# A change to a kernel

A Trainium2 kernel in raw Bass. Each change is traced through the code before it is run; then its result is given, and at the end why.

## The inputs

From the reference program:

~~~python
kernel_name = 'mk_xattn_ffn_d1_seqx_r4_9cdcb7'
~~~

The reference program's inputs, by name, type and shape:

~~~text
x: float32 [16, 128, 1024]
ctx_4096: float32 [16, 128, 1024]
L0_ffn_gate_codes: int32 [2752, 1024]
L0_ffn_gate_scales: float32 [2752, 16]
L0_ffn_up_codes: int32 [2752, 1024]
L0_ffn_up_scales: float32 [2752, 16]
L0_ffn_down_codes: int32 [1024, 2752]
L0_ffn_down_scales: float32 [1024, 43]
~~~

## The kernel

This version passes the check below. Parts that the changes do not touch are left out, as marked.

~~~python
from contextlib import ExitStack
import concourse.bass as bass
from concourse import mybir
F32 = mybir.dt.float32
F32R = mybir.dt.float32r
I32 = mybir.dt.int32
BF16 = mybir.dt.bfloat16
ALU = mybir.AluOpType
ACT = mybir.ActivationFunctionType
AX = mybir.AxisListType
P = 128
HEADS = 8
BLOCK = 64
EPS = 1e-5
WIDE = 512
XS = 4
LR = 4
# ... lines 18 to 26 left out
        self.slot, self.round = j % 2, p * (XS // 2) + j // 2
class Steps:
    def __init__(self, sem):
        self.sem, self.base, self.local = sem, 0, 0
# ... lines 31 to 34 left out
    def enter(self, p, per, first=0):
        start = self.base + self.local - first * per
        self.base, self.local, self.start, self.per = p * per + start, 0, start, per
    def leave(self, end):
        assert self.local == self.per, (self.local, self.per)
        self.base, self.local = self.start + end * self.per, 0
def wait(eng, sem, value):
    if not (isinstance(value, int) and value <= 0):
        eng.wait_ge(sem, value)
def xattn_ffn(nc, x, ctx, gu_codes, gu_scales, d_codes, d_scales, out):
    B, C, N = x.shape
    T = B * C
    GU = gu_codes.shape[0]
    KT = d_codes.shape[0]
    HT = N // P
    TB = T // WIDE
    TT = T // P
    HALF = P // 2
    QT = WIDE // P
    FULL = KT - 1
    ITEM = HT * P
# ... lines 56 to 58 left out
    x1_dram = nc.dram_tensor("x1_scratch", (B, P, N), F32).ap()
    wd_dram = nc.dram_tensor("wd_scratch", (KT, P, N), F32).ap()
    inter_dram = nc.dram_tensor("inter_scratch", (TT, P, KT, P), F32).ap()
    with ExitStack() as st:
        def sb(name, shape, dt):
            return st.enter_context(nc.sbuf_tensor(name, shape, dt))
        def sem(name):
            return st.enter_context(nc.semaphore(name))
        with nc.sbuf_tensor("early1", [P, 2 * HT * T], F32) as early1, nc.sbuf_tensor("early2", [P, 8 * ITEM], F32) as early2:
            pass
        R1 = sb("R1", [P, 2 * HT * T], F32R)
        R2 = sb("R2", [P, 8 * ITEM], F32R)
        F = sb("F", [P, 15 * N], F32)
# ... lines 72 to 93 left out
        banks = [st.enter_context(nc.psum_tensor(f"bank{i}", [P, 2, WIDE], F32)) for i in range(4)]
        xh, xl = [R1[:, :].rearrange("p (b q t n) -> p b q t n", b=TB, q=2, t=HT)[:, :, q] for q in range(2)]
        wgu = R2[:, :].rearrange("p (s q g n) -> p s q g n", s=2, q=2, g=2)
        def f(i, n=1):
            return F[:, i * N:(i + n) * N]
# ... lines 99 to 110 left out
        pCtxT, pAttn, pX2T = [banks[i][:, :, :].rearrange("p a n -> p (a n)") for i in (0, 2, 3)]
        pRdenT, pExpkT = pAttn, pCtxT
        pDen = banks[1][:, 0, 0:HT * HEADS]
        pKV = banks[1][:, 1, 0:P]
        SLICES = B // XS
        SL = N // SLICES
        assert 4 * N <= 2 * HT * WIDE and 7 * 2 * SL + SL <= 4 * ITEM
        at0 = 3 * 2 * HT * WIDE
        fcodes = early1[:, at0:at0 + 2 * N].bitcast(I32).rearrange("p (i n) -> p i n", i=2)
        fscales = early1[:, at0 + 2 * N:at0 + 4 * N].rearrange("p (i n) -> p i n", i=2)
# ... lines 121 to 143 stand in the diff
        x1_free = [sem(f"x1_free{s}") for s in range(2)]
        veps_ready, veps2_ready = sem("veps_ready"), sem("veps2_ready")
        mv_ready, rstd_ready, nmr_ready = sem("mv_ready"), sem("rstd_ready"), sem("nmr_ready")
        mv2_ready, rstd2_ready, nmr2_ready = sem("mv2_ready"), sem("rstd2_ready"), sem("nmr2_ready")
# ... lines 148 to 161 left out
        w_ready, wh_ready, wl_ready = sem("w_ready"), sem("wh_ready"), sem("wl_ready")
        wd_stored = [sem(f"wd_stored{s}") for s in range(2)]
        gate_done, up_done, silu_ready = sem("gate_done"), sem("up_done"), sem("silu_ready")
# ... lines 165 to 185 stand in the diff
            return Batch(p, k - d)
        def mixer(engine, turn, stages):
            for k in range(XS):
                turn(0, k)
            with engine.Fori(0, LOOPS) as p:
                for k in range(XS, 2 * XS):
                    turn(p, k)
            for k in range(XS, XS + stages - 1):
                turn(LOOPS, k)
        def tokens_of(v, b):
            cols = slice(b.xslot * P, (b.xslot + 1) * P)
            if isinstance(b.n, int):
                return v[:, b.xround, :, cols]
# ... lines 199 to 206 left out
        def _(sp):
            def load_codes(slot, src):
                sp.dma_start(codes[slot], src).then_inc(codes_in[slot], 16)
            def load_scales(slot, src):
                sp.dma_start(scales[slot], src.unsqueeze(1).to_broadcast([2, BLOCK, ITEM])).then_inc(scales_in[slot], 16)
            def at(a, i):
                return a[i] if isinstance(i, int) else a[bass.ds(i, 1)].rearrange("o p n -> (o p) n")
            def load_item(n, slot, cod, scl, i):
                wait(sp, code7_ready, n - 1)
                load_codes(slot, at(cod, i))
                wait(sp, w_ready, n - 1)
                load_scales(slot, at(scl, i))
            def load_x(b):
                sp.dma_start(xs[b.xslot], at(x, b.n)).then_inc(x_in[b.xslot], 16)
            def load_ctx(b):
                sp.dma_start(cs[b.slot], at(ctx, b.n)).then_inc(ctx_in[b.slot], 16)
# ... lines 223 to 238 left out
            for i in range(2):
                sp.dma_start(fscales[:, i, :], gu_scales[i].unsqueeze(1).to_broadcast([2, BLOCK, ITEM])).then_inc(fscales_in, 16)
# ... lines 241 to 252 left out
            def store_block(c, tb, rows=None):
                s = tb % 2
                sp.wait_ge(blocks_done, c * TB + tb + 1 + TB)
                if rows is None:
                    dst = inter_dram[tb * QT:(tb + 1) * QT, :, bass.ds(c, 1), :].rearrange("q p o n -> p (q o) n")
                    sp.dma_start(dst, inter[s].rearrange("p (q n) -> p q n", q=QT)).then_inc(inter_stored[s], 16)
                    return
                for a in range(2):
                    dst = inter_dram[tb * QT:(tb + 1) * QT, a * HALF:(a + 1) * HALF, c, :].rearrange("q p n -> p q n")
                    sp.dma_start(dst, inter[s][0:HALF, :].rearrange("p (q n) -> p q n", q=QT)).then_inc(inter_stored[s], 16)
            def store_wd(c, par):
                sp.wait_ge(w_ready, c * 3 + 3)
                sp.dma_start(at(wd_dram, c), w[par]).then_inc(wd_stored[par], 16)
            with sp.Fori(0, PAIRS) as p:
                for j in range(2):
# ... lines 268 to 271 left out
                    store_block(c, 0)
                    load_item(n + 3, 1 - j, d_codes, d_scales, c + 1)
                    store_block(c, 1)
# ... lines 275 to 360 stand in the diff
            m = [own.mark(nc.gpsimd.memset(a, v)) for a, v in
                 ((ident[:, :], 0.0), (headmask[:, :], 1.0), (headsel[:, :], 1.0), (halfneg[:, :], -0.5), (one[:, :], 1.0), (eps[:, :], EPS))]
            pool.wait_ge(pool_step, m[-1])
            nc.gpsimd.affine_select(out=ident[:, :], in_=ident[:, :], compare_op=ALU.not_equal, fill=1.0, base=0,
                                    pattern=[[-1, P]], channel_multiplier=1).then_inc(consts_ready, 1)
            D = P // HEADS
            for a, cols in ((headmask[:, :].rearrange("p (h d) -> p h d", h=HEADS), D), (headsel[:, :].unsqueeze(2), 1)):
                k = own.mark(nc.gpsimd.affine_select(out=a, in_=a, compare_op=ALU.is_ge, fill=0.0, base=0,
                                                     pattern=[[-D, HEADS], [0, cols]], channel_multiplier=1))
                pool.wait_ge(pool_step, k)
                nc.gpsimd.affine_select(out=a, in_=a, compare_op=ALU.is_ge, fill=0.0, base=D - 1,
                                        pattern=[[D, HEADS], [0, cols]], channel_multiplier=-1).then_inc(consts_ready, 1)
            def inverse_root(mv_ready, n, dst, mid, src, mid_ready, ready):
                pool.wait_ge(mv_ready, n + 1)
                nc.gpsimd.tensor_tensor(mid, src, eps[:, :], ALU.add).then_inc(mid_ready, 1)
                pool.wait_ge(mid_ready, n + 1)
                nc.gpsimd.tensor_tensor(dst, mid, halfneg[:, :], ALU.pow).then_inc(ready, 1)
            def mixer_turn(p, k):
                a, b, c = batch(p, k, 0), batch(p, k, 3), batch(p, k, 1)
                g, j = slice_at(p, k)
                if a:
                    wait(pool, expq_ready, a.n)
                    inverse_root(mv_ready, a.n, rstd[:, :], veps[:, :], mv[:, 1:2], veps_ready, rstd_ready)
                if g is not None and j == XS - 1:
                    pool.wait_ge(fmerged, g * 6 + 6)
                    wait(pool, fwh_ready, g)
                    nc.gpsimd.tensor_tensor(fw, fhigh, flow, ALU.add).then_inc(fsum_ready, 1)
                if b:
                    wait(pool, x2_ready, b.n)
# ... lines 390 to 394 left out
                if j == 0 and not (isinstance(p, int) and p * XS + k == 0):
                    h = p + k // XS - 1
                    pool.wait_ge(fwh_ready, h + 1)
                    nc.gpsimd.tensor_tensor(columns(wgu[:, 0, 1], h), fw, columns(wgu[:, 0, 0], h).bitcast(F32),
                                            ALU.subtract).then_inc(fwl_ready, 1)
                if c:
                    pool.wait_ge(rden_ready, c.n + 1)
                    wait(pool, rden_turned, c.n)
                    nc.gpsimd.tensor_tensor(rdenw.rearrange("p (t d) -> p t d", d=D),
                                            rden[:, :].unsqueeze(2).to_broadcast([P, HT * HEADS, D]),
# ... lines 405 to 410 stand in the diff
                if q < LR:
                    wait(act, lines_merged, (n - 1) * 6 + [4, 4, 5, 6][q])
                else:
# ... lines 414 to 419 left out
        def _(act):
            def hi_of(n, s, c, g, par):
                act.wait_ge(w_ready, n + 1)
                wait(act, up_done, (c - 1) * TB)
                nc.scalar.activation(wgu[:, par, 0, g], w[s], ACT.Copy).then_inc(wh_ready, 1)
            def flines_of(g, qs):
# ... lines 426 to 429 left out
                for q in qs:
                    wait(act, fmerged, (g - 1) * 6 + [4, 4, 5, 6][q] if q < LR else g * 6 + [1, 1, 2, 3][q - LR])
                    slope, offset = LINES[q]
                    nc.scalar.activation(flines[q % LR], fcode7, ACT.Copy, bias=offset, scale=slope).then_inc(fline_ready, 1)
            def mixer_turn(p, k):
                a, b, c = batch(p, k, 0), batch(p, k, 3), batch(p, k, 2)
                g, j = slice_at(p, k)
                if a:
                    act.wait_ge(nmr_ready, a.n + 1)
                    wait(act, attn_done, a.n - 1)
                    nc.scalar.activation(expq[a.slot], xs[a.xslot], ACT.Exp, bias=nmr[:, :], scale=rstd[:, :]).then_inc(expq_ready, 1)
                    act.wait_ge(kmax_ready, a.n + 1)
                    wait(act, expk_turned, a.n)
                    wait(act, rksum_ready, a.n)
# ... lines 444 to 464 left out
            def silu_of(c, tb):
                act.wait_ge(gate_done, c * TB + tb + 1)
                act.wait_ge(blocks_done, c * TB + tb - 1 + TB)
                nc.scalar.activation(silu[tb % 2], banks[tb][:, 0, :], ACT.Silu).then_inc(silu_ready, 1)
# ... lines 469 to 490 left out
            c = FULL - 1
# ... lines 492 to 494 left out
            hi_of(NI - 2, 1, FULL, 0, 1)
# ... lines 496 to 499 left out
            def last_block(tb):
                s = tb % 2
                act.wait_ge(gate_done, FULL * TB + tb + 1)
                act.wait_ge(blocks_done, FULL * TB + tb - 1 + TB)
# ... lines 504 to 546 stand in the diff
            def after(token):
                dve.wait_ge(dve_step, token)
            for i in range(TB):
                nc.vector.memset(credit[:, i:i + 1], 0.0).then_inc(blocks_done, 1)
            for s in range(2):
                nc.vector.memset(credit[:, TB + s:TB + s + 1], 0.0).then_inc(x1_free[s], 16)
            def centre(s, uses):
                dve.wait_ge(codes_in[s], uses)
                nc.vector.tensor_scalar(code7[s], codes[s], CENTRE, None, ALU.subtract).then_inc(code7_ready, 1)
            def merge(n, s, uses, middle=None, w_free=None):
                at = lambda q: lines[q % LR]
                vt = nc.vector
                dve.wait_ge(line_ready, n * 8 + 2)
                vt.scalar_tensor_tensor(low, at(0), 0.0, at(1), ALU.min, ALU.min).then_inc(lines_merged, 1)
                for q in (2, 3):
                    dve.wait_ge(line_ready, n * 8 + q + 1)
                    dve.wait_ge(lines_merged, n * 6 + q - 1)
                    vt.tensor_tensor(low, low, at(q), ALU.min).then_inc(lines_merged, 1)
# ... lines 565 to 567 left out
                vt.tensor_tensor(high, at(4), at(5), ALU.max).then_inc(lines_merged, 1)
                for q in (6, 7):
                    dve.wait_ge(line_ready, n * 8 + q + 1)
                    dve.wait_ge(lines_merged, n * 6 + q - 2)
                    vt.tensor_tensor(high, high, at(q), ALU.max).then_inc(lines_merged, 1)
# ... lines 573 to 576 left out
                dve.wait_ge(scales_in[s], uses)
                vt.tensor_tensor(w[s], w[s], scales[s], ALU.mult).then_inc(w_ready, 1)
            def lo_of(m, s, g, par):
                dve.wait_ge(wh_ready, m + 1)
                nc.vector.tensor_tensor(wgu[:, par, 1, g], w[s], wgu[:, par, 0, g].bitcast(F32), ALU.subtract).then_inc(wl_ready, 1)
# ... lines 582 to 589 left out
            def fmerge(g, j, i):
                if g is None or j not in (1, 2):
                    return
                dst, op = (flow, ALU.min) if j == 1 else (fhigh, ALU.max)
# ... lines 594 to 651 left out
            def chunk_pair(p):
                for j in range(2):
                    c = p * 2 + j
                    n = p * 6 + 2 + 3 * j
                    def uses(i):
# ... lines 657 to 686 left out
            lo_of(2 * FULL, 1, 0, 1)
            block_out(c, 1)
            merge(NI - 1, 0, loads(NI - 1), None, (wd_stored[0], 16 * (FULL // 2 + 1)))
            block_out(c, 2)
            block_out(c, 3)
            def last_block(tb):
                s = tb % 2
# ... lines 694 to 749 stand in the diff
                for t in range(HT):
                    i = pe.transpose(dst[:, t * P:(t + 1) * P], src[:, t * P:(t + 1) * P], ident[:, :])
                return i
            def mixer_turn(p, k):
                a, b, c = [batch(p, k, i) for i in range(3)]
                if a:
                    pe.wait_ge(ctx_in[a.slot], (a.round + 1) * 16)
                    wait(pe, expkT_ready, a.n)
                    turn_tiles(pCtxT, cs[a.slot]).then_inc(ctx_turned, 1)
                if b:
                    pe.wait_ge(rdenw_ready, b.n + 1)
                    wait(pe, x1_ready, b.n)
                    turn_tiles(pRdenT, rdenw).then_inc(rden_turned, 1)
                if a:
                    pe.wait_ge(expq_ready, a.n + 1)
                    wait(pe, rden_ready, a.n)
# ... lines 766 to 779 left out
                if a:
                    pe.wait_ge(expkT_ready, a.n + 1)
                    wait(pe, kvs_ready, a.n)
# ... lines 783 to 792 left out
            def products(dst, par, g, tb):
                for t in range(HT):
                    hi, lo = (wgu[:, par, q, g, t * P:(t + 1) * P] for q in range(2))
# ... lines 796 to 799 left out
            def gate(c, par, tb):
                pe.wait_ge(blocks_done, c * TB + tb + 1)
                if tb == 0:
                    pe.wait_ge(wl_ready, c * 2 + 1)
                products(banks[tb][:, 0, :], par, 0, tb).then_inc(gate_done, 1)
            def up(c, par, tb):
                if tb == 0:
                    pe.wait_ge(wl_ready, c * 2 + 2)
                products(banks[tb][:, 1, :], par, 1, tb).then_inc(up_done, 1)
# ... lines 809 to 823 left out
            with pe.Fori(0, PAIRS) as p:
                for j in range(2):
                    chunk(p * 2 + (1 + j), 1 - j)
            for tb in range(TB):
# ... lines 828 to 873 stand in the diff
    import concourse.bacc as bacc
    from concourse.bass_utils import run_bass_kernel_spmd as run
    x, ctx = np.ascontiguousarray(x), np.ascontiguousarray(ctx_4096)
    I, H = L0_ffn_gate_codes.shape
    full, half = I // P, I % P
    def turned(codes, scales, a, b):
        c = np.asarray(codes)[a:b].T.reshape(H // P, P, b - a).transpose(1, 0, 2)
        s = np.asarray(scales)[a:b].T.reshape(H // P, 2, b - a).transpose(1, 0, 2)
# ... lines 882 to 892 left out
    dc, ds = np.asarray(L0_ffn_down_codes).T, np.asarray(L0_ffn_down_scales).T
# ... lines 894 to 906 left out
~~~

## The check

Each version is built for the chip and then run in the instruction-level simulator with its race detector on. The run must end, and the outputs must be finite and agree with the reference within bounds. A version can fail by a data race, a semaphore race, a deadlock, NaN or inf, wrong values, a read of memory that it has not written, or a refusal by the build. The simulator fills memory that was never written with NaN and refuses most reads of bytes that still belong to an earlier tile.

## Change 1, to the kernel above

~~~diff
--- before.py
+++ after.py
@@ -121,23 +121,35 @@
         small = [early2[:, 4 * ITEM + i * 2 * SL:4 * ITEM + (i + 1) * 2 * SL].rearrange("p (i n) -> p i n", i=2) for i in range(7)]
         flines, flow, fhigh, fw = small[0:LR], small[LR], small[LR + 1], small[LR + 2]
         fcode7 = early2[:, 4 * ITEM + 14 * SL:4 * ITEM + 15 * SL].bitcast(BF16).rearrange("p (i n) -> p i n", i=2)
-        HW = KT * WIDE
-        IT = KT * P
-        wdh, wdl = [R1[:, 0:2 * HW].rearrange("p (k q n) -> p k q n", k=KT, q=2)[:, :, q] for q in range(2)]
-        WB = 2 * HT * WIDE // (2 * WIDE)
-        ih = [R2[:, 0:IT], R1[:, 2 * HW:2 * HW + IT]]
-        il = [R1[:, 2 * HW + IT:2 * HW + 2 * IT], R1[:, 2 * HW + 2 * IT:2 * HW + 3 * IT]]
-        FS = 15
-        rest = [IT, IT + WIDE, 5 * ITEM, 5 * ITEM + WIDE, 7 * ITEM, 7 * ITEM + WIDE, 4 * ITEM]
-        stage = [F[:, k * WIDE:(k + 1) * WIDE] for k in range(FS)] + \
-                [R2[:, a:a + WIDE].bitcast(F32) for a in rest]
-        it = [F[:, FS * WIDE + s * IT:FS * WIDE + (s + 1) * IT] for s in range(2)]
-        free = FS * WIDE + 2 * IT
-        xo = [F[:, free + s * WIDE:free + (s + 1) * WIDE] for s in range(2)]
-        yo = [F[:, free + (2 + s) * WIDE:free + (3 + s) * WIDE] for s in range(2)]
-        assert 2 * HW + 3 * IT <= 2 * HT * T and IT + 2 * WIDE <= 4 * ITEM and FS + len(rest) == KT
-        assert free >= 13 * N and free + 4 * WIDE <= 15 * N and IT <= 4 * ITEM
-        GROUPS = [(0, 4), (4, 8), (8, 12), (12, FS), (FS, FS + 2), (FS + 2, FS + 4), (FS + 4, FS + 6), (FS + 6, KT)]
+        NR = FULL // 4
+        NM = TT // 2
+        NG = NR * NM
+        KW = 4 * NR
+        assert FULL == KW + 1 and KT == KW + 2 and NM >= 8 and 2 * NM * N == HT * T
+        HALF_X = HT * T
+        yacc = early1[:, HALF_X:].rearrange("p (m t n) -> p m t n", m=NM, t=2)
+        wform = [[R1[:, (2 * i + q) * N:(2 * i + q + 1) * N].rearrange("p (k n) -> p k n", k=2) for q in range(2)] for i in range(7)]
+        sform = [R1[:, (14 + q) * N:(15 + q) * N] for q in range(2)]
+        AB = 6 * P
+        aform = [[R2[:, (2 * b + q) * AB:(2 * b + q + 1) * AB] for q in range(2)] for b in range(2)]
+        restw = [[R2[:, 4 * AB + (2 * k + q) * N:4 * AB + (2 * k + q + 1) * N] for q in range(2)] for k in range(2)]
+        resti = R2[:, 4 * AB + 4 * N:4 * AB + 4 * N + 6 * P].rearrange("p (t k n) -> p t k n", t=2, k=3)
+        assert 16 * N == HALF_X and 4 * AB + 4 * N + 6 * P <= 8 * ITEM and 4 * AB <= 4 * ITEM
+        stage = [f(0), f(1)]
+        base = f(2, 4).rearrange("p (k n) -> p k n", k=4)
+        B21, B22, B11, B12 = [base[:, k:k + 2, h * WIDE:(h + 1) * WIDE] for k in (0, 2) for h in range(2)]
+        T1, T2, T3, T4 = [f(6 + i).rearrange("p (k n) -> p k n", k=2) for i in range(4)]
+        wsource = [B11, B21, T3, T2, B22, T1, T4]
+        BK = 2 * P
+        blocks = [[stage[b][:, i * BK:(i + 1) * BK] for i in range(4)] for b in range(2)]
+        stemp = f(10)
+        S1, S2, S3, S4 = [stemp[:, i * BK:(i + 1) * BK] for i in range(4)]
+        snap_a, snap_q, snap_u2, snap_u4 = [F[:, 11 * N + i * WIDE:11 * N + (i + 1) * WIDE] for i in range(4)]
+        restw_in_f = [f(13), f(14)]
+        irest = [f(13 + b)[:, 0:4 * P].rearrange("p (t k n) -> p t k n", t=2, k=2) for b in range(2)]
+        bankX = [banks[0][:, 1, :], banks[1][:, 0, :]]
+        bankW, bankQ, bankY, bankV, bankZ = banks[1][:, 1, :], banks[2][:, 1, :], banks[3][:, 1, :], banks[0][:, 0, :], banks[2][:, 0, :]
+        POOL_SLOTS = (4, 6)
         consts_ready = sem("consts_ready")
         x_in = [sem(f"x_in{s}") for s in range(XS)]
         ctx_in = [sem(f"ctx_in{s}") for s in range(2)]
@@ -165,21 +177,24 @@
         blocks_done = sem("blocks_done")
         up_copied = sem("up_copied")
         inter_stored = [sem(f"inter_stored{s}") for s in range(2)]
-        stage_in = [sem(f"stage_in{g}") for g in range(len(GROUPS))]
-        wdh_ready, wdl_ready = sem("wdh_ready"), sem("wdl_ready")
-        inter_in = [sem(f"inter_in{s}") for s in range(2)]
-        late_in = [sem(f"late_in{s}") for s in range(2)]
-        x1_in = [sem(f"x1_in{s}") for s in range(2)]
-        ih_ready, il_ready = sem("ih_ready"), sem("il_ready")
-        ih_first, il_first = sem("ih_first"), sem("il_first")
-        down_step, y_ready = sem("down_step"), sem("y_ready")
-        y_stored = [sem(f"y_stored{s}") for s in range(2)]
+        stage_in = [sem(f"stage_in{b}") for b in range(2)]
+        base_in, restw_in = sem("base_in"), sem("restw_in")
+        irest_in = [sem(f"irest_in{b}") for b in range(2)]
+        y_in = [sem(f"y_in{m}") for m in range(NM)]
+        ha_ready, la_ready, hs_ready, ls_ready = sem("ha_ready"), sem("la_ready"), sem("hs_ready"), sem("ls_ready")
+        s_step, s_ready, t_ready = sem("s_step"), sem("s_ready"), sem("t_ready")
+        hw_ready, lw_ready, lwp_ready = sem("hw_ready"), sem("lw_ready"), sem("lwp_ready")
+        hrw_ready, lrw_ready, hr_ready, lr_ready = sem("hrw_ready"), sem("lrw_ready"), sem("hr_ready"), sem("lr_ready")
+        product_done, rest_done, z_done = sem("product_done"), sem("rest_done"), sem("z_done")
+        a_ready, q_ready, u2_ready, u4_ready = sem("a_ready"), sem("q_ready"), sem("u2_ready"), sem("u4_ready")
+        a_added, q_added, u2_added, u4_added = sem("a_added"), sem("q_added"), sem("u2_added"), sem("u4_added")
+        y11_done, y12_done, y21_done, y22_done, z_added = [sem(n) for n in ("y11_done", "y12_done", "y21_done", "y22_done", "z_added")]
+        y_stored = sem("y_stored")
         dve_step = sem("dve_step")
         pool_step = sem("pool_step")
         NCONST = 3
         LOOPS = B // XS - 1
         PAIRS = FULL // 2
-        TILES = 2 * TT
         def batch(p, k, d):
             if isinstance(p, int) and not 0 <= p * XS + k - d < B:
                 return None
@@ -275,86 +290,81 @@
                     load_item(n + 4, j, gu_codes, gu_scales, c * 2 + 4)
                     store_block(c, 2)
                     store_block(c, 3)
-            def load_stage(half, g):
-                a, b = GROUPS[g]
-                src = wd_dram[a:b, :, half * WIDE:(half + 1) * WIDE].rearrange("k p n -> p k n")
-                if a < FS:
-                    dst = F[:, a * WIDE:b * WIDE].rearrange("p (k n) -> p k n", n=WIDE)
-                else:
-                    r = rest[a - FS]
-                    dst = R2[:, r:r + (b - a) * WIDE].bitcast(F32).rearrange("p (k n) -> p k n", n=WIDE)
-                sp.dma_start(dst, src).then_inc(stage_in[g], 16)
-            def load_tile(t, slot, half, cols=(0, KT)):
-                g = t + half * TT
-                wait(sp, il_ready, g - 1)
-                a, b = cols
-                dst = it[slot][:, a * P:b * P].rearrange("p (k n) -> p k n", n=P)
-                src = inter_dram[t] if isinstance(t, int) else \
-                    inter_dram[bass.ds(t, 1)].rearrange("o p k n -> (o p) k n")
-                sp.dma_start(dst, src[:, a:b, :]).then_inc(inter_in[slot], 16)
+            def load_stage(g):
+                r, m = g // NM, g % NM
+                for q in range(2):
+                    sp.wait_ge(inter_stored[q], 32 * (4 * r + 4))
+                wait(sp, la_ready, g - 1)
+                sp.dma_start(stage[g % 2].rearrange("p (t k n) -> p t k n", t=2, k=4),
+                             inter_dram[2 * m:2 * m + 2, :, 4 * r:4 * r + 4, :].rearrange("t p k n -> p t k n")).then_inc(stage_in[g % 2], 16)
+            def load_base(r):
+                for q in range(2):
+                    sp.wait_ge(wd_stored[q], 16 * (2 * r + 2))
+                wait(sp, lw_ready, 5 * r)
+                wait(sp, lwp_ready, 2 * r)
+                wait(sp, t_ready, 4 * r)
+                sp.dma_start(base, wd_dram[4 * r:4 * r + 4].rearrange("k p n -> p k n")).then_inc(base_in, 16)
+            def load_y(m):
+                sp.dma_start(yacc[:, m], x1_dram[2 * m:2 * m + 2].rearrange("t p n -> p t n")).then_inc(y_in[m], 16)
             c = FULL - 1
             load_item(NI - 1, 0, d_codes, d_scales, KT - 1)
             store_wd(c, c % 2)
             store_block(c, 0)
             store_block(c, 1)
             sp.wait_ge(code7_ready, NI)
-            sp.wait_ge(wd_stored[0], 16 * (FULL // 2 + 1))
-            sp.wait_ge(wd_stored[1], 16 * (FULL // 2))
-            load_stage(0, 0)
+            load_stage(0)
+            load_stage(1)
             sp.wait_ge(w_ready, NI)
             sp.dma_start(wd_dram[KT - 1], w[0]).then_inc(wd_stored[0], 16)
-            load_stage(0, 1)
+            load_base(0)
             store_block(c, 2)
-            load_stage(0, 2)
-            sp.wait_ge(wd_stored[0], 16 * (FULL // 2 + 2))
-            for s in range(2):
-                sp.wait_ge(inter_stored[s], 16 * 2 * FS)
-            load_tile(0, 0, 0, (0, FS))
             store_block(c, 3)
-            load_stage(0, 3)
             store_block(FULL, 0, HALF)
-            load_tile(1, 1, 0, (0, FS))
             store_block(FULL, 1, HALF)
-            sp.wait_ge(up_done, FULL * TB)
-            load_stage(0, 4)
-            load_stage(0, 5)
+            sp.wait_ge(gate_done, FULL * TB + 3)
+            for m in range(NM // 2):
+                load_y(m)
             store_block(FULL, 2, HALF)
-            load_stage(0, 6)
+            sp.wait_ge(gate_done, FULL * TB + 4)
+            for m in range(NM // 2, NM):
+                load_y(m)
             store_block(FULL, 3, HALF)
-            sp.wait_ge(gate_done, TB * KT)
-            load_stage(0, 7)
-            for s in range(2):
-                sp.wait_ge(inter_stored[s], 16 * (2 * FULL + 4))
-            for t in range(2):
-                sp.dma_start(it[t][:, FS * P:].rearrange("p (k n) -> p k n", n=P),
-                             inter_dram[t, :, FS:, :]).then_inc(late_in[t], 16)
-            def load_x1(t, slot, half):
-                sp.dma_start(xo[slot], at(x1_dram, t)[:, half * WIDE:(half + 1) * WIDE]).then_inc(x1_in[slot], 16)
-            def store_y(t, slot, half):
-                sp.wait_ge(y_ready, t + half * TT + 1)
-                sp.dma_start(at(out, t)[:, half * WIDE:(half + 1) * WIDE], yo[slot]).then_inc(y_stored[slot], 16)
-            def tile_pair(q, half):
-                for s in range(2):
-                    t = q * 2 + s
-                    load_tile(t, s, half)
-                    store_y(t - 2, s, half)
-                    load_x1(t, s, half)
-            for half in range(2):
-                for t in range(2):
-                    if half:
-                        load_tile(t, t, half)
-                        store_y(TT - 2 + t, t, half - 1)
-                    load_x1(t, t, half)
-                tile_pair(1, half)
-                if half == 0:
-                    for g in range(len(GROUPS)):
-                        load_stage(1, g)
-                with sp.Fori(2, TT // 2) as q:
-                    tile_pair(q, half)
-            for s in range(2):
-                store_y(TT - 2 + s, s, 1)
-            for s in range(2):
-                sp.wait_ge(y_stored[s], 16 * TT)
+            def load_irest(m):
+                wait(sp, lr_ready, m - 1)
+                sp.dma_start(irest[m % 2], inter_dram[2 * m:2 * m + 2, :, KW:KT, :].rearrange("t p k n -> p t k n")).then_inc(irest_in[m % 2], 16)
+            def store_y(m, t):
+                sp.dma_start(at(out, 2 * m + t), yacc[:, m, t]).then_inc(y_stored, 16)
+            def store_pair(m):
+                g = NG - NM + m
+                sp.wait_ge(y22_done, g + 1)
+                sp.wait_ge(y21_done, g + 1)
+                store_y(m, 1)
+                sp.wait_ge(y11_done, g + 1)
+                sp.wait_ge(y12_done, g + 1)
+                store_y(m, 0)
+            for g in range(NG):
+                r, m = g // NM, g % NM
+                if g + 2 < NG:
+                    load_stage(g + 2)
+                if m == 2 and r + 1 < NR:
+                    load_base(r + 1)
+                if r == NR - 2 and m == 3:
+                    for q in range(2):
+                        sp.wait_ge(inter_stored[q], 16 * (2 * FULL + 4))
+                    sp.wait_ge(wd_stored[0], 16 * (FULL // 2 + 2))
+                    for k in range(2):
+                        sp.dma_start(restw_in_f[k], wd_dram[KW + k]).then_inc(restw_in, 16)
+                if r == NR - 2 and m == 6:
+                    sp.wait_ge(lrw_ready, 2)
+                    load_irest(0)
+                    load_irest(1)
+                if r == NR - 1:
+                    if m + 2 < NM:
+                        load_irest(m + 2)
+                    if m:
+                        store_pair(m - 1)
+            store_pair(NM - 1)
+            sp.wait_ge(y_stored, 16 * TT)
         @block.gpsimd
         def _(pool):
             own = Steps(pool_step)
@@ -405,6 +415,35 @@
                                             one[:, :].unsqueeze(2).to_broadcast([P, HT * HEADS, D]),
                                             ALU.mult).then_inc(rdenw_ready, 1)
             mixer(pool, mixer_turn, 4)
+            def add(out, term):
+                return nc.gpsimd.tensor_tensor(out, out, term, ALU.add)
+            def add_u4(g):
+                pool.wait_ge(u4_ready, g + 1)
+                add(yacc[:, g % NM, 0, WIDE:], snap_u4).then_inc(u4_added, 1)
+            def lo_w(r, i):
+                pool.wait_ge(hw_ready, 7 * r + i + 1)
+                nc.gpsimd.tensor_tensor(wform[i][1], wsource[i], wform[i][0].bitcast(F32), ALU.subtract).then_inc(lwp_ready, 1)
+            for i in POOL_SLOTS:
+                lo_w(0, i)
+            for g in range(NG):
+                r, m = g // NM, g % NM
+                if g:
+                    add_u4(g - 1)
+                if m == 0 and r:
+                    for i in POOL_SLOTS:
+                        lo_w(r, i)
+                if r == 0:
+                    pool.wait_ge(y_in[m], 16)
+                pool.wait_ge(a_ready, g + 1)
+                add(yacc[:, m, 0, 0:WIDE], snap_a).then_inc(a_added, 1)
+                pool.wait_ge(q_ready, g + 1)
+                if r == NR - 1:
+                    pool.wait_ge(z_added, m + 1)
+                add(yacc[:, m, 1, :].rearrange("p (h n) -> p h n", h=2), snap_q.unsqueeze(1).to_broadcast([P, 2, WIDE])).then_inc(q_added, 1)
+                pool.wait_ge(u2_ready, g + 1)
+                pool.wait_ge(q_added, g + 1)
+                add(yacc[:, m, 1, 0:WIDE], snap_u2).then_inc(u2_added, 1)
+            add_u4(NG - 1)
         def lines_of(act, n, s, middle=None):
             act.wait_ge(code7_ready, n + 1)
             for q in range(8):
@@ -504,43 +543,73 @@
                 nc.scalar.activation(silu[s][0:HALF, :], banks[tb][0:HALF, 0, :], ACT.Silu).then_inc(silu_ready, 1)
                 act.wait_ge(inter_stored[s], 16 * (2 * FULL + 2 * (tb // 2)))
                 nc.scalar.copy(inter[s][0:HALF, :], banks[tb][HALF:P, 0, :]).then_inc(up_copied, 1)
-            def split_weights(half, a=0, b=KT):
-                for k in range(a, b):
-                    for g, (start, _) in enumerate(GROUPS):
-                        if start == k:
-                            act.wait_ge(stage_in[g], 16 * (half + 1))
-                    if half:
-                        act.wait_ge(down_step, KT * (TT - 1) + k + 1)
-                    nc.scalar.copy(wdh[:, k, :], stage[k]).then_inc(wdh_ready, 1)
-            def split_tile(g, slot, uses):
-                act.wait_ge(inter_in[slot], uses)
-                wait(act, down_step, (g - 1) * KT)
-                nc.scalar.copy(ih[slot], it[slot]).then_inc(ih_ready, 1)
+            def hi_a(g):
+                act.wait_ge(stage_in[g % 2], 16 * (g // 2 + 1))
+                wait(act, product_done, 7 * (g - 1))
+                nc.scalar.copy(aform[g % 2][0], stage[g % 2][:, 0:AB]).then_inc(ha_ready, 1)
+            def hi_s(g):
+                act.wait_ge(s_ready, g + 1)
+                wait(act, product_done, 7 * (g - 1) + 6)
+                nc.scalar.copy(sform[0], stemp).then_inc(hs_ready, 1)
+            T_ORDER = {5: 1, 2: 2, 3: 3, 6: 4}
+            def hi_w(r, i):
+                act.wait_ge(base_in, 16 * (r + 1))
+                if i in T_ORDER:
+                    act.wait_ge(t_ready, 4 * r + T_ORDER[i])
+                if r:
+                    act.wait_ge(product_done, 7 * (r * NM - 1) + i + 1)
+                nc.scalar.copy(wform[i][0], wsource[i]).then_inc(hw_ready, 1)
+            def hi_rest(m):
+                act.wait_ge(irest_in[m % 2], 16 * (m // 2 + 1))
+                wait(act, rest_done, m)
+                nc.scalar.copy(resti[:, :, 0:2, :], irest[m % 2]).then_inc(hr_ready, 1)
+            def snapshot(dst, bank, step, g, freed, ready):
+                act.wait_ge(product_done, 7 * g + step)
+                wait(act, freed, g)
+                nc.scalar.copy(dst, bank).then_inc(ready, 1)
+            act.wait_ge(up_done, FULL * TB)
+            hi_a(0)
             last_block(0)
-            split_weights(0, 0, WB // 2)
+            for i in range(4):
+                hi_w(0, i)
             last_block(1)
-            split_weights(0, WB // 2, WB + WB // 2)
+            for i in range(4, 7):
+                hi_w(0, i)
+            hi_s(0)
             last_block(2)
-            act.wait_ge(inter_in[0], 16)
-            act.wait_ge(up_done, FULL * TB)
-            nc.scalar.copy(ih[0][:, 0:FS * P], it[0][:, 0:FS * P]).then_inc(ih_first, 1)
             last_block(3)
-            split_weights(0, WB + WB // 2, FS)
-            act.wait_ge(inter_in[1], 16)
-            nc.scalar.copy(ih[1][:, 0:FS * P], it[1][:, 0:FS * P]).then_inc(ih_first, 1)
-            split_weights(0, FS, KT)
-            for t in range(2):
-                act.wait_ge(late_in[t], 16)
-                nc.scalar.copy(ih[t][:, FS * P:], it[t][:, FS * P:]).then_inc(ih_ready, 1)
-            for half in range(2):
-                g0, u0 = half * TT, 16 * half * TT // 2
-                if half:
-                    split_tile(g0, 0, u0 + 16)
-                    split_weights(half)
-                    split_tile(g0 + 1, 1, u0 + 16)
-                with act.Fori(0, TT // 2 - 1) as q:
-                    for s in range(2):
-                        split_tile(q * 2 + (g0 + 2 + s), s, q * 16 + (u0 + 32))
+            act.wait_ge(wd_stored[0], 16 * (FULL // 2 + 2))
+            act.wait_ge(wd_stored[1], 16 * (FULL // 2))
+            for g in range(NG):
+                r, m = g // NM, g % NM
+                turn = m == NM - 1 and r + 1 < NR
+                x = bankX[g % 2]
+                if r == NR - 1 and m + 1 < NM:
+                    hi_rest(m + 1)
+                snapshot(snap_a, x, 1, g, a_added, a_ready)
+                if turn:
+                    hi_w(r + 1, 0)
+                if g + 1 < NG:
+                    hi_a(g + 1)
+                if turn:
+                    hi_w(r + 1, 1)
+                snapshot(snap_q, bankQ, 3, g, q_added, q_ready)
+                snapshot(snap_u2, x, 4, g, u2_added, u2_ready)
+                if turn:
+                    for i in (2, 3, 4):
+                        hi_w(r + 1, i)
+                if g + 1 < NG:
+                    hi_s(g + 1)
+                snapshot(snap_u4, x, 6, g, u4_added, u4_ready)
+                if turn:
+                    for i in (5, 6):
+                        hi_w(r + 1, i)
+                if r == NR - 2 and m == 5:
+                    for k in range(2):
+                        act.wait_ge(restw_in, 32)
+                        nc.scalar.copy(restw[k][0], restw_in_f[k]).then_inc(hrw_ready, 1)
+                if r == NR - 2 and m == NM - 1:
+                    hi_rest(0)
         @block.vector
         def _(dve):
             own = Steps(dve_step)
@@ -694,56 +763,101 @@
                 dve.wait_ge(silu_ready, FULL * TB + tb + 1)
                 dve.wait_ge(up_copied, tb + 1)
                 nc.vector.tensor_tensor(inter[s][0:HALF, :], inter[s][0:HALF, :], silu[s][0:HALF, :], ALU.mult).then_inc(blocks_done, 1)
-            def split_weights(half, a=0, b=KT):
-                for k in range(a, b):
-                    dve.wait_ge(wdh_ready, half * KT + k + 1)
-                    nc.vector.tensor_tensor(wdl[:, k, :], stage[k], wdh[:, k, :].bitcast(F32), ALU.subtract).then_inc(wdl_ready, 1)
-            def lo_of_tile(slot, a=0, b=FULL):
-                cols = slice(a * P, b * P)
-                return nc.vector.tensor_tensor(il[slot][:, cols], it[slot][:, cols], ih[slot].bitcast(F32)[:, cols], ALU.subtract)
-            def lo_last(slot):
-                h = ih[slot].bitcast(F32)
-                nc.vector.tensor_tensor(ih[slot][HALF:P, FULL * P:], it[slot][HALF:P, FULL * P:], h[HALF:P, FULL * P:],
-                                        ALU.subtract).then_inc(il_ready, 1)
-            def split_tile(g, slot):
-                dve.wait_ge(ih_ready, g + 1)
-                lo_of_tile(slot)
-                lo_last(slot)
-            def tile_out(g, slot, uses):
-                dve.wait_ge(down_step, (g + 1) * KT)
-                dve.wait_ge(x1_in[slot], uses)
-                wait(dve, y_stored[slot], uses - 16)
-                nc.vector.tensor_tensor(yo[slot], xo[slot], banks[slot][:, 0, :], ALU.add).then_inc(y_ready, 1)
-            for tb, (a, b) in enumerate(((0, WB // 2), (WB // 2, WB + WB // 2), (0, 0), (WB + WB // 2, FS))):
-                last_block(tb)
-                split_weights(0, a, b)
-            for t in range(2):
-                dve.wait_ge(ih_first, t + 1)
-                lo_of_tile(t, 0, FS).then_inc(il_first, 1)
-            split_weights(0, FS, KT)
-            for half in range(2):
-                g0 = half * TT
-                if half:
-                    split_tile(g0, 0)
-                    split_weights(half)
-                    tile_out(g0 - 1, 1, 16 * (TT // 2))
-                    split_tile(g0 + 1, 1)
-                else:
-                    for t in range(2):
-                        dve.wait_ge(ih_ready, t + 1)
-                        lo_of_tile(t, FS)
-                        lo_last(t)
-                tile_out(g0, 0, 16 * (half * TT // 2 + 1))
-                split_tile(g0 + 2, 0)
-                tile_out(g0 + 1, 1, 16 * (half * TT // 2 + 1))
-                with dve.Fori(0, TT // 2 - 2) as q:
-                    for s in range(2):
-                        g = q * 2 + (g0 + 3 + s)
-                        split_tile(g, 1 - s)
-                        tile_out(g - 1, s, q * 16 + 16 * (half * TT // 2 + 2))
-                split_tile(g0 + TT - 1, 1)
-                tile_out(g0 + TT - 2, 0, 16 * (half + 1) * TT // 2)
-            tile_out(TILES - 1, 1, 16 * TT)
+            def sub(out, x, y):
+                return nc.vector.tensor_tensor(out, x, y, ALU.subtract)
+            def s_forms(g):
+                b12, b11, b22, b21 = blocks[g % 2]
+                dve.wait_ge(stage_in[g % 2], 16 * (g // 2 + 1))
+                wait(dve, ls_ready, g)
+                nc.vector.tensor_tensor(S1, b21, b22, ALU.add).then_inc(s_step, 1)
+                sub(S3, b11, b21)
+                dve.wait_ge(s_step, 2 * g + 1)
+                sub(S2, S1, b11).then_inc(s_step, 1)
+                dve.wait_ge(s_step, 2 * g + 2)
+                sub(S4, b12, S2).then_inc(s_ready, 1)
+            def lo_a(g):
+                dve.wait_ge(ha_ready, g + 1)
+                sub(aform[g % 2][1], stage[g % 2][:, 0:AB], aform[g % 2][0].bitcast(F32)).then_inc(la_ready, 1)
+            def lo_s(g):
+                dve.wait_ge(hs_ready, g + 1)
+                sub(sform[1], stemp, sform[0].bitcast(F32)).then_inc(ls_ready, 1)
+            def t_form(r, i):
+                dve.wait_ge(base_in, 16 * (r + 1))
+                if i == 3:
+                    wait(dve, lwp_ready, 2 * r)
+                if i == 2:
+                    dve.wait_ge(t_ready, 4 * r + 1)
+                if i == 3:
+                    dve.wait_ge(t_ready, 4 * r + 3)
+                out, x, y = [(T1, B12, B11), (T3, B22, B12), (T2, B22, T1), (T4, B21, T2)][i]
+                sub(out, x, y).then_inc(t_ready, 1)
+            def lo_w(r, i):
+                dve.wait_ge(hw_ready, 7 * r + i + 1)
+                sub(wform[i][1], wsource[i], wform[i][0].bitcast(F32)).then_inc(lw_ready, 1)
+            def lo_rest(m):
+                dve.wait_ge(hr_ready, m + 1)
+                src = irest[m % 2]
+                sub(resti[:, :, 2, :], src[:, :, 0, :], resti[:, :, 0, :].bitcast(F32))
+                low_half = resti[HALF:P, :, 1, :]
+                sub(low_half, src[HALF:P, :, 1, :], low_half.bitcast(F32)).then_inc(lr_ready, 1)
+            def gather(out, bank, step, g, added, done):
+                dve.wait_ge(product_done, 7 * g + step)
+                dve.wait_ge(added, g + 1)
+                nc.vector.tensor_tensor(out, bank, out, ALU.add).then_inc(done, 1)
+            def y11(g):
+                gather(yacc[:, g % NM, 0, 0:WIDE], bankW, 2, g, a_added, y11_done)
+            def late_sums(g):
+                y = yacc[:, g % NM]
+                gather(y[:, 1, 0:WIDE], bankV, 7, g, u2_added, y21_done)
+                dve.wait_ge(u4_ready, g + 1)
+                gather(y[:, 1, WIDE:], bankX[g % 2], 6, g, q_added, y22_done)
+                gather(y[:, 0, WIDE:], bankY, 5, g, u4_added, y12_done)
+            for i in range(4):
+                t_form(0, i)
+            s_forms(0)
+            lo_a(0)
+            last_block(0)
+            for i in range(4):
+                lo_w(0, i)
+            last_block(1)
+            lo_w(0, 5)
+            lo_s(0)
+            last_block(2)
+            last_block(3)
+            for g in range(NG):
+                r, m = g // NM, g % NM
+                turn = m == NM - 1 and r + 1 < NR
+                if g:
+                    lo_s(g)
+                if m == 0 and r:
+                    lo_w(r, 3)
+                    lo_w(r, 5)
+                if g:
+                    late_sums(g - 1)
+                if r == NR - 1:
+                    y22 = yacc[:, m, 1, WIDE:]
+                    dve.wait_ge(z_done, m + 1)
+                    nc.vector.tensor_tensor(y22, bankZ, y22, ALU.add).then_inc(z_added, 1)
+                if turn:
+                    lo_w(r + 1, 0)
+                if g + 1 < NG:
+                    s_forms(g + 1)
+                    lo_a(g + 1)
+                if r == NR - 1 and m + 1 < NM:
+                    lo_rest(m + 1)
+                y11(g)
+                if r + 1 < NR and 3 <= m < 7:
+                    t_form(r + 1, m - 3)
+                if turn:
+                    lo_w(r + 1, 1)
+                    lo_w(r + 1, 2)
+                if r == NR - 2 and m == 5:
+                    for k in range(2):
+                        dve.wait_ge(hrw_ready, k + 1)
+                        sub(restw[k][1], restw_in_f[k], restw[k][0].bitcast(F32)).then_inc(lrw_ready, 1)
+                if r == NR - 2 and m == NM - 1:
+                    lo_rest(0)
+            late_sums(NG - 1)
         @block.tensor
         def _(pe):
             def turn_tiles(dst, src):
@@ -828,46 +942,68 @@
                 pe.wait_ge(blocks_done, FULL * TB + tb + 1)
                 pe.wait_ge(wl_ready, GU)
                 products(banks[tb][:, 0, :], 1, 0, tb).then_inc(gate_done, 1)
-            def tile(g, slot, half, first=False, k0=0):
-                pe.wait_ge(il_ready, g + 1)
-                wait(pe, y_ready, g - 1)
-                dst = banks[slot][:, 0, :]
-                for k in range(k0, KT):
-                    if first:
-                        pe.wait_ge(wdl_ready, half * KT + k + 1)
-                    h, l = (v[slot][:, k * P:(k + 1) * P] for v in (ih, il))
-                    if k < FULL:
-                        pe.matmul(dst, h, wdh[:, k, :], start=(k == 0), stop=False)
-                        pe.matmul(dst, h, wdl[:, k, :], start=False, stop=False)
-                        i = pe.matmul(dst, l, wdh[:, k, :], start=False, stop=False)
+            DVE_SLOTS = [i for i in range(7) if i not in POOL_SLOTS]
+            def product(g, i, dst, stationary, start, onto=False):
+                r, m = g // NM, g % NM
+                if m == 0:
+                    if i in POOL_SLOTS:
+                        pe.wait_ge(lwp_ready, 2 * r + POOL_SLOTS.index(i) + 1)
                     else:
-                        pe.matmul(dst, h, wdh[:, k, :], start=False, stop=False)
-                        i = pe.matmul(dst, h, wdl[:, k, :], start=False, stop=True)
-                    i.then_inc(down_step, k0 + 1 if k == k0 else 1)
-            def first_part(t):
-                dst, h, l = banks[t][:, 0, :], ih[t], il[t]
-                pe.wait_ge(blocks_done, FULL * TB + TB + t + 1)
-                pe.wait_ge(ih_first, t + 1)
-                for k in range(FS):
-                    if t == 0:
-                        pe.wait_ge(wdl_ready, k + 1)
-                    pe.matmul(dst, h[:, k * P:(k + 1) * P], wdh[:, k, :], start=(k == 0), stop=False)
-                    pe.matmul(dst, h[:, k * P:(k + 1) * P], wdl[:, k, :], start=False, stop=False)
-                pe.wait_ge(il_first, t + 1)
-                for k in range(FS):
-                    pe.matmul(dst, l[:, k * P:(k + 1) * P], wdh[:, k, :], start=False, stop=False)
-            for t in range(2):
-                first_part(t)
-            for t in range(2):
-                tile(t, t, 0, t == 0, FS)
-            for half in range(2):
-                g0 = half * TT
-                if half:
-                    tile(g0, 0, half, True)
-                    tile(g0 + 1, 1, half)
-                with pe.Fori(0, TT // 2 - 1) as q:
-                    for s in range(2):
-                        tile(q * 2 + (g0 + 2 + s), s, half)
+                        pe.wait_ge(lw_ready, 5 * r + DVE_SLOTS.index(i) + 1)
+                wh, wl = wform[i]
+                for k in range(2):
+                    h, l = (v[:, k * P:(k + 1) * P] for v in stationary)
+                    pe.matmul(dst, h, wh[:, k, :], start=start and k == 0, stop=False, skip_group_check=onto)
+                    pe.matmul(dst, h, wl[:, k, :], start=False, stop=False, skip_group_check=onto)
+                    last = pe.matmul(dst, l, wh[:, k, :], start=False, stop=k == 1, skip_group_check=onto)
+                last.then_inc(product_done, 1)
+            def rest(dst, t, h, stop):
+                cols = slice(h * WIDE, (h + 1) * WIDE)
+                hi, both, lo = (resti[:, t, i, :] for i in range(3))
+                pe.matmul(dst, hi, restw[0][0][:, cols], start=True, stop=False)
+                pe.matmul(dst, hi, restw[0][1][:, cols], start=False, stop=False)
+                pe.matmul(dst, lo, restw[0][0][:, cols], start=False, stop=False)
+                pe.matmul(dst, both, restw[1][0][:, cols], start=False, stop=False)
+                return pe.matmul(dst, both, restw[1][1][:, cols], start=False, stop=stop)
+            for g in range(NG):
+                r, m = g // NM, g % NM
+                x = bankX[g % 2]
+                a12, a11, a22 = [[aform[g % 2][q][:, i * BK:(i + 1) * BK] for q in range(2)] for i in range(3)]
+                s1, s2, s3, s4 = [[sform[q][:, i * BK:(i + 1) * BK] for q in range(2)] for i in range(4)]
+                fresh = r < NR - 1
+                if not fresh:
+                    pe.wait_ge(lrw_ready, 2)
+                    pe.wait_ge(lr_ready, m + 1)
+                    pe.wait_ge(up_copied, TB)
+                    wait(pe, z_added, m)
+                    rest(bankZ, 1, 1, True).then_inc(z_done, 1)
+                    pe.wait_ge(y11_done, g)
+                    rest(bankW, 0, 0, False)
+                    pe.wait_ge(y21_done, g)
+                    rest(bankV, 1, 0, False)
+                    pe.wait_ge(y12_done, g)
+                    rest(bankY, 0, 1, False).then_inc(rest_done, 1)
+                pe.wait_ge(la_ready, g + 1)
+                if g == 1:
+                    pe.wait_ge(up_copied, 2)
+                wait(pe, y22_done, g - 1)
+                wait(pe, u4_ready, g - 1)
+                product(g, 0, x, a11, True)
+                wait(pe, y11_done, g)
+                product(g, 1, bankW, a12, fresh)
+                pe.wait_ge(ls_ready, g + 1)
+                wait(pe, q_ready, g)
+                product(g, 2, bankQ, s3, True)
+                pe.wait_ge(a_ready, g + 1)
+                product(g, 3, x, s2, False, True)
+                wait(pe, y12_done, g)
+                product(g, 4, bankY, s4, fresh)
+                pe.wait_ge(u2_ready, g + 1)
+                product(g, 5, x, s1, False, True)
+                if g == 0:
+                    pe.wait_ge(up_copied, 1)
+                wait(pe, y21_done, g)
+                product(g, 6, bankV, a22, fresh)
 def kernel(x, ctx_4096, L0_ffn_gate_codes, L0_ffn_gate_scales, L0_ffn_up_codes, L0_ffn_up_scales,
            L0_ffn_down_codes, L0_ffn_down_scales):
     import numpy as np
~~~

### Trace

1. Hunks.
- Buffers: `yacc` in `early1` (upper half of R1's bytes); `wform`, `sform` in lower R1; `aform`, `restw`, `resti` in R2; `stage`, `base`, T, S, `snap_*`, `irest` in F; seven PSUM half-tensors named.
- New semaphores for a Strassen down projection.
- SP: `load_stage`, `load_base`, `load_y`, `load_irest`, stores from `yacc`.
- Pool: `lo_w`, adds into `yacc`.
- ACT: hi copies, PSUM snapshots.
- DVE: S and T forms, lo parts, `gather`.
- PE: seven products per g, `rest`.

2. Sizes. The old `FS + len(rest) == KT` gives KT=22, FULL=21, NR=5, KW=20. `pCtxT` spans 2·512, so N=1024, HT=8. `16 * N == HALF_X` gives T=2048, TT=16, NM=8, TB=4, NG=40. `2*NM*N`=16384 holds; 3072+4096+768=7936 ≤ 8192; 3072 ≤ 4096. The asserts hold and no tensor grows.

3. Algebra. Stage order is (t, k): `blocks` = b12 (t0, k0-1), b11 (t0, k2-3), b22 (t1, k0-1), b21 (t1, k2-3). B21, B22 are k0-1, B11, B12 are k2-3; consistent. x runs P1, then P1+S2·T2=U2, then U2+S1·T1=U4. y11 = P1+a12·B21; y12 = U4+S4·B22; y22 = Q+U4; y21 = Q+U2+a22·(B21−T2). This is Winograd's form with the sign folded into T4. `rest` adds chunks 20 and 21 once at r=4.

4. Banks. Each half of `banks[i]` is 2 KiB, one bank. X0, X1, W, Q, Y, V, Z take seven distinct banks. The Trainium skill, "PSUM — Partial Sum Buffer", states that two engines on one bank and quadrant collide, reads included. ACT and DVE both read x after step 6: is that ordered? `dve.wait_ge(u4_ready, g + 1)` precedes the y22 gather. PE's `onto` products wait `a_ready` and `u2_ready` at g+1. Reuse of x at g waits `y22_done` g−1, which is gather g−2. Closed.

5. Banks against the last gate. `last_block` reads half 0 of each `banks[tb]`. V (`banks[0]` half 0) waits `up_copied` 1; X1 waits `up_copied` 2; Z waits TB. The copy follows the silu in ACT's FIFO queue. X0 is the up half of block 0, last read by DVE in `block_out(c, 0)`; PE's `blocks_done` wait at FULL*TB+tb+1+… reaches 85..88, which with 4 credits covers blocks 80..83. Closed.

6. R1 against xh/xl. R1 holds 4 blocks of 8192; `wform` 0..3 lie in block 0, 4..6 and `sform` in block 1, `yacc` in blocks 2 and 3. `hi_w(0, 0..3)` follows `last_block(0)` with `gate_done` 85; 4..6 and `hi_s(0)` follow `gate_done` 86. `load_y` 0..3 waits 87, 4..7 waits 88. All after the last PE read of those blocks. `aform` (R2 0..3072, par 0) waits `up_done` 84.

7. F against the earlier phase. `load_stage(0)`/`(1)` overwrite f(0), f(1) after `code7_ready` NI; `load_base(0)` overwrites f(2..5) after `w_ready` NI. The assignment of codes, scales, lines and `w` in F is in lines 99 to 110, left out. `load_base(0)` follows the store of `w[0]` with no wait for that store; the old stages covered f(0..7.5) under similar timing, with stage group 1 (f2,f3) issued at the same spot. The later explicit `act.wait_ge(wd_stored[0], 192)` before the snapshots suggests `w` at f(11), f(12). DVE's `t_form(0, i)` writes f(6..9) and `s_forms` f(10) after the final merge on DVE; layout not printed.

8. DRAM waits. Each chunk stores two blocks per `inter_stored[q]`, 32 per chunk; `32*(4r+4)` at r=0 is 128, at r=4 is 640 (chunks 0..19). Can other increments meet the wait? At `load_stage(0)` SP has already issued chunk 20's blocks 0 and 1; the semaphore stands far beyond 128, and 128 is a value earlier waited through by inter-buffer reuse. `wd_stored[q]` 16(2r+2): 32 to 160, met by five pairs of serialized stores. `inter_stored` 16·46=736 = 42 full + 4 half stores; `wd_stored[0]` 192 = 11+1 stores. Counts agree with the removed constants.

9. Stage reuse. `load_stage(g)` waits `la_ready` g−1, i.e. `lo_a(g-2)`, which follows `hi_a(g-2)` and, on DVE's queue, `s_forms(g-2)`. `stage_in[b]`: the next DMA issues only after consumers waited. `base_in`: `load_base(r+1)` waits `lw_ready` 5(r+1), `lwp_ready` 2(r+1), `t_ready` 4(r+1). Closed.

10. T rewrites. `t_form(r+1)` writes T1, T3, T2 read by DVE `lo_w` and ACT; it waits `base_in` 16(r+2), transitively after all `lo_w(r)`. S: `s_forms(g)` waits `ls_ready` g. `sub(S3…)` carries no increment, but `s_ready` rides a later DVE instruction. `lo_s` reads S3 after `hs_ready`. Closed.

11. `yacc` ordering across rounds. Pool's add to y11 at g versus DVE's `y11(g-8)`: `a_ready` g+1 follows product 0 of g, after PE's earlier wait `y11_done` g−1. q add at g: after product 2, PE has waited `y21_done` g−1 and `y22_done` g−1, covering g−8. `add_u4`: after `y12_done` g. `u2` add waits `q_added`. The `z_added` add at g=32+m: `z_done` follows PE's waits on `y22_done` for g−3 or later; `y_in` is covered through Pool's r=0 waits. Pool's q add waits `z_added`. Closed.

12. Deadlock, middle g. DVE: `lo_s(g)` needs `hi_s(g)`, product 7(g−1)+6; `late_sums(g-1)` needs product 7g, `u4_added` g (Pool, `u4_ready` g). PE product 0 of g needs `la_ready` g+1, made in DVE trip g−1, needing `hi_a(g)`, product 7(g−1). No cycle. Turn g=7: DVE `lo_w(1,0)` needs `hi_w(1,0)`, product 50 and `base_in` 32. SP's `load_base(1)` at g=2 follows `load_stage(4)`. Product 1 of g=7 needs `y11_done` 7, from trip 6. `lo_w(1,2)` needs `hi_w(1,2)`, after snapshot u2, product 4 of g=7, needing `ls_ready` 8 (already) and `u2_added` 7. Progress holds. `hw_ready` order 0..6 is kept.

13. r=4. PE `rest` at g needs `lr_ready` m+1 (DVE trip g−1; needs `hi_rest(m)`, `rest_done` m, which waits `y12_done` g−1 from `late_sums` earlier in that trip). At g=32 `pe.wait_ge(y21_done, 32)`: DVE does `lo_s(32)`, `lo_w(4,3)`, `lo_w(4,5)`, then `late_sums(31)`; `hi_w(4,5)` needs only product 223. Fine. SP: `load_irest(m+2)` waits `lr_ready` m+1; at m=0 it is 1. `irest` overwrites `restw_in_f` after `lrw_ready` 2, and ACT's copies precede that. `hi_rest` rewrites `resti` after `rest_done`. `lo_rest`'s two subs touch disjoint slices; both inputs of the second start at partition 64.

14. Startup. DVE `t_form(0)` waits `base_in`, issued after `w_ready` NI but ahead of `store_block(c, 2)`; DVE has passed the merge. ACT `hi_a(0)` needs `load_stage(0)`, after `store_block(c,1)` and `code7_ready` NI, all earlier on DVE. `y_stored` 256 = 16 stores.

15. Legality. Pool touches SBUF only; each gather has one PSUM input; `yacc` is F32 and never a PE operand. `early1` is already used after release in the passing code; `yacc` is DMA-written under that name before any read. Semaphores grow by about 35, below the 256 on the core, of which some are reserved.

16. Weighing. No certain fault appears. Riskiest are the overwrites of F under an unprinted layout (step 7) and `load_y` over xh/xl, closed by `sp.wait_ge(gate_done, FULL * TB + 3)` and `+ 4`. Strassen with hi/lo splits should stay within tolerance. A pass is forecast.

Verdict before the run: it passes the check (chance of passing: 66 in 100).

### Result

The version passed the check. It also gave the right result on a Trainium2 chip.

## Why change 1 passed

A near version failed with a data race:

~~~text
PsumBankConflict: PSUM bank conflict (core 0): DVE READ(bank0) and the earlier Activation READ(bank0) both use PSUM bank 1, partitions 0-31, and nothing orders them: the earlier instruction is Activation instruction #788 and engine DVE is only synchronized with Activation instructions through #787.
Prior Instruction I-2023 : ACT TensorCopy wait:S[product_done]>=6 out=[dt.float32@F_set+12800:[[15360, 128], [1, 512]]] in=[dt.float32@bank0_set+512:[[1024, 128], [1, 512]]]  update:S[u4_ready]++1
[cut]
~~~

From that version to this one:

~~~diff
--- before.py
+++ after.py
@@ -810,4 +810,5 @@
                 y = yacc[:, g % NM]
                 gather(y[:, 1, 0:WIDE], bankV, 7, g, u2_added, y21_done)
+                dve.wait_ge(u4_ready, g + 1)
                 gather(y[:, 1, WIDE:], bankX[g % 2], 6, g, q_added, y22_done)
                 gather(y[:, 0, WIDE:], bankY, 5, g, u4_added, y12_done)
~~~

The tightest place is the shared bank `x = bankX[g % 2]`, which two engines read once `product_done` reaches `7 * g + 6`. ACT copies it into `snap_u4`, and DVE adds it into `y[:, 1, WIDE:]`. The Trainium skill, "PSUM — Partial Sum Buffer", gives the rule: two engines on one bank and quadrant collide, read against read included. The message applies the same rule.

The ACT instruction in the message is the `snap_u4` snapshot at g=0. It waits `product_done>=6`, reads `bank0_set+512` (`bankX[0]`) and writes F at 12800 = 11·1024 + 3·512. The DVE side is cut from the message; it is likely the `y22_done` gather.

Without the added line, that gather waits only on `product_done` and `q_added`. The `y21_done` gather before it waits on `u2_added`. None of these follows `u4_ready`, and `u4_added` is awaited one gather too late. DVE's last tie to ACT, #787, is likely `hi_s(1)`, reached through `lo_s(1)`; it stands directly before the snapshot, #788.

`dve.wait_ge(u4_ready, g + 1)` puts the gather after the completed copy. PE's accesses to `x` were already ordered by `a_ready`, `u2_ready`, `y22_done` and `u4_ready`. The near version on a chip is not run; by the skill page an overlap there raises `PSUM_COLLISION` and corrupts reads.

The trace in hindsight. Step 4 decided it: it asked whether the ACT and DVE reads of `x` are ordered and closed on `dve.wait_ge(u4_ready, g + 1)`, the line the near version lacks.

Step 15, "Semaphores grow by about 35", is false: 45 are added and 24 removed, a net 21.

Step 13, "`hi_w(4,5)` needs only product 223", is false: it also waits on `base_in` 80 and `t_ready` 17.

Step 7 rested on the left-out layout of F and guessed `w` at f(11), f(12). Step 8's claim that 128 was waited through earlier rested on left-out lines. The pass shows no race at either place, and the results stayed within bounds; the position of `w` stays unconfirmed.

To carry over. When a raw Bass change lets ScalarE and VectorE both read one PSUM accumulator after the same matmul semaphore, check that one reader waits on the other's completion semaphore. A common wait on the producer does not order two reads of one bank and quadrant.
